# A change to a kernel

A Trainium2 kernel in raw Bass. Each change is traced through the code before it is run; then its result is given, and at the end why.

## The inputs

From the reference program:

~~~python
kernel_name = 'mk_vit_tower_postln_d1_tok_img256_r4_0890c2'
~~~

The reference program's inputs, by name, type and shape:

~~~text
x: float32 [128, 64, 64, 64]
L0_tok_ln_q_w: float32 [64]
L0_tok_ln_q_b: float32 [64]
L0_tok_Wq: float32 [64, 64]
L0_tok_ln_kv_w: float32 [64]
L0_tok_ln_kv_b: float32 [64]
L0_tok_Wkv: float32 [128, 64]
L0_tok_proj_w: float32 [64, 64]
L0_tok_proj_b: float32 [64]
L0_attn_w_qkv: float32 [64, 192]
L0_attn_w_proj: float32 [64, 64]
L0_attn_b_proj: float32 [64]
L0_attn_slopes: float32 [8]
L0_ffn_router_w: float32 [8, 64]
L0_ffn_w1: float32 [8, 64, 64]
L0_ffn_b1: float32 [8, 64]
L0_ffn_w2: float32 [8, 64, 64]
L0_ffn_b2: float32 [8, 64]
~~~

## The kernel

This version passes the check below. Parts that the changes do not touch are left out, as marked.

~~~python
from contextlib import ExitStack
import concourse.bass as bass
from concourse import mybir
ALU = mybir.AluOpType
ACT = mybir.ActivationFunctionType
AX = mybir.AxisListType.X
F32 = mybir.dt.float32
F16 = mybir.dt.float16
I32 = mybir.dt.int32
def vit_tower_kernel(nc, x, ln_q_w, ln_q_b, Wq, ln_kv_w, ln_kv_b, Wkv, proj_w, proj_b,
                     w_qkv, w_proj, b_proj, slopes, router_w, w1, b1, w2, b2, out):
    P = 128
    B, C, HH, WW = x.shape
# ... lines 14 to 17 left out
    D = C // HEADS
    E = router_w.shape[0]
    SL = 2 * HEADS
    UNITS = B
    TOK_SCALE = float(C) ** -0.5
    ATT_SCALE = float(D) ** -0.5
    EPS = 1e-5
    WS = 64.0
# ... lines 26 to 29 left out
    def done(i, r, lag, per, plus=0):
# ... lines 31 to 35 left out
    def pairs(i, r, back, per=1):
# ... lines 37 to 41 left out
    def chain(eng, sem, base):
        n = [0]
        def link(ins):
            n[0] += 1
            ins.then_inc(sem, 1)
            eng.wait_ge(sem, base + n[0])
        return link, n
# ... lines 49 to 59 left out
    with ExitStack() as ctx:
        def sb(name, shape, dt=F32):
            return ctx.enter_context(nc.sbuf_tensor(name, shape, dt))
        def sem(name):
            return ctx.enter_context(nc.semaphore(name))
        ps = ctx.enter_context(nc.psum_tensor("ps", [P, 8, 512], F32))
        psf = ps[:].rearrange("p b c -> p (b c)")
        KB = ps[:, 0, :]
        CB = ps[:, 1, :]
        VB = ps[:, 2, :]
        SCB = [ps[:, 3, :], ps[:, 4, :]]
        SB = ps[:, 5, :]
        B6 = ps[:, 6, :]
        B7 = ps[:, 7, :]
# ... lines 74 to 81 stand in the diff
        w_ckv = sb("w_ckv", [P, 3 * P])
        selk = sb("selk", [P, TG])
        selv = sb("selv", [P, TG])
        selbk = sb("selbk", [P, SL])
        w_qc = sb("w_qc", [P, 2 * P])
# ... lines 87 to 89 left out
        w_ap = sb("w_ap", [P, P])
        bp_row = sb("bp_row", [P, P])
        bv_col = sb("bv_col", [P, 1])
        pb_col = sb("pb_col", [P, 1])
        decay = sb("decay", [P, HEADS, P])
# ... lines 95 to 100 stand in the diff
            sm = sb1("sm", [P, SL * P])
            cat = sm[:, 0:4 * P].rearrange("p (j c) -> p j c", j=4)
# ... lines 103 to 111 left out
            pos = sb1("pos", [P, 3])
# ... lines 113 to 146 left out
            VW = 4 * D + D
# ... lines 148 to 158 left out
            s_zero = sem("s_zero")
            s_pool0 = sem("s_pool0")
            s_set = sem("s_set")
            s_dve0 = sem("s_dve0")
# ... lines 163 to 211 left out
            oT_done = sem("oT_done")
            pr_done = sem("pr_done")
# ... lines 214 to 219 stand in the diff
            def row(ap, n):
# ... lines 221 to 227 stand in the diff
                    (rows[0:64, 2, :], Wkv[64:128, :]), (rows[64:128, 2, :], Wkv[64:128, :]),
                    (rows[0:64, 3, :], proj_w), (rows[64:128, 3, :], proj_w),
# ... lines 230 to 242 left out
                for dst, src in todo:
                    sp.dma_start(dst, src).then_inc(ld_w, 16)
                assert len(todo) == LOADS
                def load(i, r):
                    sp.wait_ge(v_pe, done(i, r, 4, ST))
                    for b in range(ST):
                        sp.dma_start(xb[:, r, b * PX // ST:(b + 1) * PX // ST].rearrange("p (a w) -> p a w", w=WW),
                                     xr[r // 2, r % 2, b, bass.ds(i, 1)].rearrange("o p a w -> (o p) a w")).then_inc(
# ... lines 251 to 256 stand in the diff
            @block.tensor
            def _(pe):
                pe.wait_ge(s_dve0, 1)
# ... lines 260 to 262 left out
                nc.tensor.transpose(ps[:, 1, 2 * P:3 * P], qd_tok[:], ident[:]).then_inc(s_pe0, 1)
                pe.wait_ge(s_dve0, 2)
                def step(i, r):
                    s = r % 2
                    o = 1 - s
                    W = 4 * D
                    def selected():
                        if there(i, r, 1):
# ... lines 271 to 279 left out
                            mm.then_inc(sel_pe, 1)
                    def turned():
                        if there(i, r, 1):
                            pe.wait_ge(sev_done, done(i, r, 1, 1))
                            pe.wait_ge(den_done, done(i, r, 2, 1))
                            sv = ssb[:].rearrange("p (t d) -> p d t", d=ST)
                            for d in range(ST):
                                nc.tensor.transpose(SB[:, d * P:(d + 1) * P], sv[:, d, :], ident[:])
                            nc.tensor.matmul(sgr[:, :, 25:26], qqT[:, o, :], selbk[:], start=True,
                                             stop=True).then_inc(tr_pe, 1)
# ... lines 290 to 421 left out
            def _(act):
# ... lines 423 to 429 left out
                def step(i, r):
# ... lines 431 to 503 left out
                    if there(i, r, -1):
                        act.wait_ge(tq_pe, done(i, r, -1, 1))
                        nc.scalar.activation(qqT[:, o, :], B6[:, 0:P], ACT.Identity,
                                             bias=bq_c[:, 0:1]).then_inc(qq_done, 1)
                    centred(3)
                    if there(i, r, 2):
                        act.wait_ge(agT_pe, done(i, r, 2, 1))
                        act.wait_ge(pj_done, done(i, r, 3, 1))
                        nc.scalar.activation(aggT[:], B6[:, 0:P], ACT.Identity, bias=bv_col[:, 0:1],
                                             scale=1.0 / WS).then_inc(agT_ev, 1)
                    if there(i, r, 1):
                        act.wait_ge(s3_done, done(i, r, 1, 1))
                        nc.scalar.activation(sgr[:, :, 0:SL], sgr[:, :, 0:SL], ACT.Exp,
                                             scale=TOK_SCALE / WS).then_inc(ex_done, 1)
                    values(3)
                units(act, step)
            @block.gpsimd
# ... lines 521 to 533 stand in the diff
                    link(nc.gpsimd.memset(blockmask[64 * m:64 * m + 64, 64 * m:64 * m + 64], 1.0))
# ... lines 535 to 537 left out
                def step(i, r):
                    s = r % 2
                    o = 1 - s
                    if there(i, r, 2):
# ... lines 542 to 545 left out
                        for j in range(4):
                            at = slice(j * W4 * D, (j + 1) * W4 * D)
# ... lines 548 to 552 left out
                        for j in range(2):
                            pool.wait_ge(pv_ch, done(i, r, 2, ST, j - 1))
                            nc.gpsimd.tensor_tensor(pv[:, j * 4 * P:(j + 1) * 4 * P], pv[:, j * 4 * P:(j + 1) * 4 * P],
                                                    pv[:, (j + 2) * 4 * P:(j + 3) * 4 * P],
                                                    ALU.add).then_inc(pv_done, 1)
# ... lines 558 to 585 left out
            def _(dve):
# ... lines 587 to 623 left out
                link(V.tensor_scalar(w_qc[:, P:2 * P], w_ckv[:, 0:P], 1.0 / N, None, ALU.mult))
                link(V.tensor_copy(w_avki[:, 2 * P:3 * P], w_ckv[:, 0:P]))
                for t in (w_ap, bp_row):
                    th = t[:].rearrange("p (m c) -> p m c", c=C)
# ... lines 628 to 634 stand in the diff
                link(V.tensor_scalar(w_qc[:, 0:P], w_qc[:, 0:P], 1.0 / N, None, ALU.mult))
                link(V.tensor_scalar(w_ckv[:, P:3 * P], w_ckv[:, P:3 * P], WS, None, ALU.mult))
                link(V.tensor_copy(qdec[:], ps[:, 1, 2 * P:3 * P]))
                V.tensor_tensor(decay[:], decay[:], tril[:].unsqueeze(1).to_broadcast([P, HEADS, P]),
                                ALU.mult).then_inc(s_dve0, 1)
                dve.wait_ge(s_dve0, 2)
                def heads(ap):
                    return ap.rearrange("p (m c) -> p m c", c=C)
                def step(i, r):
# ... lines 644 to 726 left out
                    if there(i, r, 1):
# ... lines 728 to 732 left out
                        V.tensor_tensor(sn, sn, sb2[:].unsqueeze(1).to_broadcast([P, N, SL]),
                                        ALU.add).then_inc(s3_done, 1)
# ... lines 735 to 742 left out
                    if there(i, r, 1):
# ... lines 744 to 747 left out
                        V.tensor_reduce(den[:], sn.rearrange("p n j -> p j n"), AX, ALU.add).then_inc(den_done, 1)
                        dve.wait_ge(den_done, done(i, r, 1, 1))
                        link(V.reciprocal(rden[:], den[:]))
                        assert n[0] == 5
# ... lines 752 to 781 stand in the diff
            y2 = sb2("y2", [P, 4 * P])
# ... lines 783 to 802 stand in the diff
            gelu_done = sem("gelu_done")
            bc_done = sem("bc_done")
            hc_done = sem("hc_done")
            dn_done = sem("dn_done")
# ... lines 807 to 812 stand in the diff
            out_done = [sem("out_done0"), sem("out_done1")]
            UB = [ps[:, 0:2, :], ps[:, 2:4, :]]
# ... lines 815 to 886 stand in the diff
                            sp.dma_start(out[bass.ds(i * 8 + 4 * s + 2 * a, 2), c * P:(c + 1) * P, :].rearrange(
                                "m p d -> p m d"), outb[:, s, k * P:(k + 1) * P].rearrange(
                                "p (m d) -> p m d", m=2)).then_inc(out_done[s], 16)
                with sp.Fori(0, G // 2) as i:
                    store(i, 0)
# ... lines 892 to 1149 stand in the diff
        'L0_ffn_router_w', 'L0_ffn_w1', 'L0_ffn_b1', 'L0_ffn_w2', 'L0_ffn_b2']
# ... lines 1151 to 1168 left out
~~~

## The check

Each version is built for the chip and then run in the instruction-level simulator with its race detector on. The run must end, and the outputs must be finite and agree with the reference within bounds. A version can fail by a data race, a semaphore race, a deadlock, NaN or inf, wrong values, a read of memory that it has not written, or a refusal by the build. The simulator fills memory that was never written with NaN and refuses most reads of bytes that still belong to an earlier tile. The race detector takes semaphore waits and drains, with what follows from them, as order. Queue order serves between TensorE's matmuls and transposes, except in the row-tile case below; on another engine it does not order a compute instruction's write after an earlier compute instruction's read, whatever the distance. It also counts as data races, when nothing orders them, two engines on one PSUM bank and 32-partition quadrant, reads included; two matmuls from different row tiles of one tiling mode into one bank and quadrant; and two Pool instructions in which different Q7 cores both read or both write the same 16 partitions, the cores being counted from each operand's start partition. A wait on an engine's compute instruction covers its earlier compute instructions. Most reads of SBUF or PSUM bytes last written under another tensor's name are refused, padding included.

## Change 1, to the kernel above

~~~diff
--- before.py
+++ after.py
@@ -74,8 +74,6 @@
         TG = 4 * ST * 2
         sgr = SB.rearrange("p (n w) -> p n w", w=TG)
         ident = sb("ident", [P, P])
-        centre2 = sb("centre2", [P, P])
-        ones = sb("ones", [P, P])
         blockmask = sb("blockmask", [P, P])
         headmask = sb("headmask", [P, SL])
         hm4 = sb("hm4", [P, 4])
@@ -95,6 +93,12 @@
         kdec = sb("kdec", [P, HEADS])
         qdec = sb("qdec", [P, P])
         h1 = sb("h1", [P, UNITS, P])
+        w1p = sb("w1p", [P, E // 2, P])
+        w2p = sb("w2p", [P, E // 2, C])
+        rt = sb("rt", [P, 2 * E])
+        b1p = sb("b1p", [P, E // 2])
+        b2v = sb("b2v", [P, P])
+        ld2 = sem("ld2")
         with ExitStack() as early:
             def sb1(name, shape, dt=F32):
                 return early.enter_context(nc.sbuf_tensor(name, shape, dt))
@@ -214,6 +218,7 @@
             lt_done = sem("lt_done")
             h1_done = sem("h1_done")
             LOADS = 24
+            LOADS2 = 2 * (4 * (E // 2) + 1 + 2)
             block = early.enter_context(nc.Block())
             xr = x.rearrange("(i q n) c (s a b) w -> q s b i (n c) a w", q=2, n=2, s=2, b=ST)
             NL = ST
@@ -221,7 +226,7 @@
                 return ap.unsqueeze(0).to_broadcast([P, n])
             @block.sync
             def _(sp):
-                sp.wait_ge(s_zero, 8)
+                sp.wait_ge(s_zero, 9)
                 todo = [
                     (rows[0:64, 0, :], Wq), (rows[64:128, 0, :], Wq),
                     (rows[0:64, 1, :], Wkv[0:64, :]), (rows[64:128, 1, :], Wkv[0:64, :]),
@@ -251,6 +256,19 @@
                                          x_in[r], 16)
                 for r in range(4):
                     load(0, r)
+                late_todo = []
+                for m in range(2):
+                    h = slice(64 * m, 64 * m + 64)
+                    for p in range(E // 2):
+                        late_todo += [(w1p[h, p, 0:C], w1[2 * p, :, :]), (w1p[h, p, C:P], w1[2 * p + 1, :, :]),
+                                      (w2p[h, p, :], w2[2 * p + m, :, :]), (b1p[h, p:p + 1], b1[2 * p + m, :].unsqueeze(1))]
+                    late_todo += [(rt[h, m * E:(m + 1) * E], router_w.rearrange("e c -> c e"))]
+                    for hl in range(2):
+                        at = 32 * m + hl * E
+                        late_todo += [(b2v[at:at + E, h], b2)]
+                assert len(late_todo) == LOADS2
+                for dst, src in late_todo:
+                    sp.dma_start(dst, src, allow_slow_non_contiguous=True).then_inc(ld2, 16)
                 with sp.Fori(1, UNITS // 4) as i:
                     for r in range(4):
                         load(i, r)
@@ -521,13 +539,14 @@
             def _(pool):
                 for t in (w_aq, w_ap, w_avki, vpad, ident, blockmask):
                     nc.gpsimd.memset(t[:], 0.0).then_inc(s_zero, 1)
-                nc.gpsimd.memset(ones[:], 1.0).then_inc(s_zero, 1)
+                for t in (rt, b2v):
+                    nc.gpsimd.memset(t[:], 0.0).then_inc(s_zero, 1)
                 nc.gpsimd.memset(headmask[:], 1.0).then_inc(s_zero, 1)
                 nc.gpsimd.iota(diffi[:], pattern=[[1, P]], base=0, channel_multiplier=-1).then_inc(s_pool0, 1)
                 nc.gpsimd.iota(posi[:], pattern=[[0, 1]], base=0, channel_multiplier=1).then_inc(s_pool0, 1)
                 link, n = chain(pool, s_pool0, 2)
                 pool.wait_ge(s_pool0, 2)
-                pool.wait_ge(s_zero, 8)
+                pool.wait_ge(s_zero, 9)
                 link(nc.gpsimd.affine_select(out=ident[:], in_=ident[:], compare_op=ALU.not_equal, fill=1.0, base=0,
                                              pattern=[[-1, P]], channel_multiplier=1))
                 for m in range(2):
@@ -628,7 +647,7 @@
                     link(V.tensor_reduce(col[:, 4:6], th, AX, ALU.add))
                     link(V.tensor_scalar(col[:, 6:8], col[:, 4:6], -1.0 / C, None, ALU.mult))
                     link(V.tensor_tensor(th, th, col[:, 6:8].unsqueeze(2).to_broadcast([P, 2, C]), ALU.add))
-                V.tensor_scalar(centre2[:], w_ckv[:, 0:P], 2.0, None, ALU.mult).then_inc(s_dve0, 1)
+                V.tensor_copy(pos[:, 2:3], pos[:, 1:2]).then_inc(s_dve0, 1)
                 dve.wait_ge(s_pe0, 1)
                 for j, dst in ((0, w_qc[:, 0:P]), (1, w_ckv[:, 2 * P:3 * P]), (2, w_ckv[:, P:2 * P]), (3, w_pj[:])):
                     link(V.tensor_tensor(dst, ps[:, 0, j * P:(j + 1) * P], blockmask[:], ALU.mult))
@@ -752,30 +771,27 @@
                 units(dve, step)
         G = UNITS // 4
         NP = E // 2
+        T = 8
         with ExitStack() as late:
             def sb2(name, shape, dt=F32):
                 return late.enter_context(nc.sbuf_tensor(name, shape, dt))
-            w1p = sb2("w1p", [P, NP, P])
-            w2p = sb2("w2p", [P, NP, C])
-            rt = sb2("rt", [P, 2 * E])
-            b1p = sb2("b1p", [P, NP])
-            b2v = sb2("b2v", [P, 4, P])
-            b2h = sb2("b2h", [P, 4, P], F16)
-            b2l = sb2("b2l", [P, 4, P], F16)
-            selj = sb2("selj", [P, 8 * E])
-            sel = sb2("sel", [P, 8 * E, C], F16)
+            b2h = sb2("b2h", [P, P], F16)
+            b2l = sb2("b2l", [P, P], F16)
+            selj = sb2("selj", [P, E])
+            sel = sb2("sel", [P, E, C], F16)
             ident16 = sb2("ident16", [P, P], F16)
-            lg = sb2("lg", [P, 2 * UNITS, E])
-            ra = sb2("ra", [P, 2 * UNITS, E])
-            rb = sb2("rb", [P, 2 * UNITS, E])
-            comb = sb2("comb", [P, 2 * UNITS, E])
-            cmb = sb2("cmb", [P, G, 2, 8 * E], F16)
-            r1 = sb2("r1", [P, 2 * UNITS])
-            r2 = sb2("r2", [P, 2 * UNITS])
+            wst = sb2("wst", [P, 2, NP])
+            lg = sb2("lg", [P, 2, T, E])
+            ra = sb2("ra", [P, T, E])
+            rb = sb2("rb", [P, T, E])
+            rest = sb2("rest", [P, T, E])
+            comb = sb2("comb", [P, T, E])
+            cmb = sb2("cmb", [P, 2, 4, 64], F16)
+            top = sb2("top", [P, 8, T])
             rank = sb2("rank", [P, E])
             st = sb2("st", [P, 2, 4 * P])
-            tokT = sb2("tokT", [P, 2, 4 * P])
-            cbT = sb2("cbT", [P, 2, P], F16)
+            tokT = sb2("tokT", [P, 4, 4 * P])
+            cbT = sb2("cbT", [P, 2, 4 * P], F16)
             hid = sb2("hid", [P, 4, 2, 4 * P])
             yT = sb2("yT", [P, 4 * P])
             y = sb2("y", [P, 2, 4 * P])
@@ -783,20 +799,18 @@
             nst = sb2("nst", [P, 4, 8])
             yrs2 = sb2("yrs2", [P, 2, 8])
             outb = sb2("outb", [P, 2, 4 * P])
-            ld2 = sem("ld2")
             z2 = sem("z2")
-            st_a = sem("st_a")
-            tr_a = sem("tr_a")
-            tv_a = sem("tv_a")
+            w_ch = sem("w_ch")
+            w_set = sem("w_set")
+            st_b = sem("st_b")
+            tr_t = sem("tr_t")
+            ev_t = sem("ev_t")
             lg_pe = sem("lg_pe")
             lg_done = sem("lg_done")
             rt_ch = sem("rt_ch")
-            rt_sub = sem("rt_sub")
-            rt_exp = sem("rt_exp")
+            gap_done = sem("gap_done")
+            th_done = sem("th_done")
             comb_done = sem("comb_done")
-            st_b = sem("st_b")
-            tr_t = sem("tr_t")
-            ev_t = sem("ev_t")
             tr_c = sem("tr_c")
             ev_c = sem("ev_c")
             up_done = sem("up_done")
@@ -807,6 +821,7 @@
             ev_yt = sem("ev_yt")
             tr_y = sem("tr_y")
             ev_y = sem("ev_y")
+            add_done = sem("add_done")
             sq_done = sem("sq_done")
             y_ch = sem("y_ch")
             y_done = sem("y_done")
@@ -815,72 +830,61 @@
             BB = [ps[:, 4, :], ps[:, 5, :]]
             YB = ps[:, 6, :]
             TB = ps[:, 7, :]
-            def gdone(i, s, lag, per, plus=0):
+            RCH = 17
+            YCH = 10
+            def gdone(i, r, lag, per, plus=0):
                 if isinstance(i, int):
-                    return max(0, max(0, min(G, 2 * i + s - lag + 1)) * per + plus)
-                return i * (2 * per) + (s - lag + 1) * per + plus
-            def gthere(i, s, lag):
-                return not isinstance(i, int) or 0 <= 2 * i + s - lag < G
+                    return max(0, max(0, min(G, 4 * i + r - lag + 1)) * per + plus)
+                return i * (4 * per) + (r - lag + 1) * per + plus
+            def gthere(i, r, lag):
+                return not isinstance(i, int) or 0 <= 4 * i + r - lag < G
             def groups(eng, step):
-                for i in (0, 1):
-                    step(i, 0)
-                    step(i, 1)
-                with eng.Fori(2, G // 2 - 1) as i:
-                    step(i, 0)
-                    step(i, 1)
-                step(G // 2 - 1, 0)
-                step(G // 2 - 1, 1)
-                step(G // 2, 0)
+                step(-1, 1)
+                step(-1, 2)
+                step(-1, 3)
+                for r in range(4):
+                    step(0, r)
+                with eng.Fori(1, G // 4 - 1) as i:
+                    for r in range(4):
+                        step(i, r)
+                for r in range(4):
+                    step(G // 4 - 1, r)
+                step(G // 4, 0)
+                step(G // 4, 1)
             block2 = late.enter_context(nc.Block())
-            LOADS2 = 8 + 4 * NP + 16
             @block2.gpsimd
             def _(pool):
-                for t in (rt, b2v):
-                    nc.gpsimd.memset(t[:], 0.0).then_inc(z2, 1)
+                nc.gpsimd.memset(cmb[:], 0.0).then_inc(z2, 1)
                 for e in range(E):
                     nc.gpsimd.memset(rank[:, e:e + 1], float(E - e)).then_inc(z2, 1)
-                def stage(i, s):
-                    pool.wait_ge(tr_t, gdone(i, s, 2, 1))
-                    nc.gpsimd.tensor_copy(st[:, s, :].rearrange("p (k c) -> p k c", c=P),
-                                          h1[:, bass.ds(i * 8 + 4 * s, 4), :]).then_inc(st_b, 1)
-                def step(i, s):
+                def tokens_of(i, r, ahead):
+                    return h1[:, bass.ds(i * 16 + 4 * (r + ahead), 4), :]
+                def step(i, r):
+                    s = r % 2
                     o = 1 - s
-                    if gthere(i, s, -2):
-                        stage(i + 1, s)
-                    if gthere(i, s, 1):
-                        pool.wait_ge(ev_y, gdone(i, s, 1, 1))
-                        pool.wait_ge(y_ch, gdone(i, s, 2, 10, -9))
+                    if gthere(i, r, -3):
+                        pool.wait_ge(tr_t, gdone(i, r, -1, 1))
+                        nc.gpsimd.tensor_copy(st[:, o, :].rearrange("p (k c) -> p k c", c=P),
+                                              tokens_of(i, r, 3)).then_inc(st_b, 1)
+                    if gthere(i, r, 2):
+                        pool.wait_ge(y_ch, gdone(i, r, 2, YCH))
+                        pool.wait_ge(out_done[s], 64 * (2 * i + (r - 2) // 2))
+                        nc.gpsimd.tensor_tensor(
+                            outb[:, s, :].rearrange("p (t c) -> p t c", c=C),
+                            y[:, s, :].rearrange("p (t c) -> p t c", c=C),
+                            yrs2[:, s, :].unsqueeze(2).to_broadcast([P, T, C]), ALU.mult).then_inc(y_done, 1)
+                    if gthere(i, r, 1):
+                        pool.wait_ge(ev_y, gdone(i, r, 1, 1))
+                        yv = y[:, o, :].rearrange("p (k c) -> p k c", c=P)
+                        nc.gpsimd.tensor_tensor(yv, yv, tokens_of(i, r, -1), ALU.add).then_inc(add_done, 1)
+                        pool.wait_ge(add_done, gdone(i, r, 1, 1))
+                        pool.wait_ge(y_ch, gdone(i, r, 2, YCH, 1 - YCH))
                         nc.gpsimd.tensor_tensor(y2[:], y[:, o, :], y[:, o, :], ALU.mult).then_inc(sq_done, 1)
-                        pool.wait_ge(y_ch, gdone(i, s, 1, 10))
-                        pool.wait_ge(out_done[o], 64 * (i - 1 if s == 0 else i))
-                        nc.gpsimd.tensor_tensor(
-                            outb[:, o, :].rearrange("p (t c) -> p t c", c=C),
-                            y[:, o, :].rearrange("p (t c) -> p t c", c=C),
-                            yrs2[:, o, :].unsqueeze(2).to_broadcast([P, 8, C]), ALU.mult).then_inc(y_done, 1)
-                pool.wait_ge(lg_done, G)
-                stage(0, 0)
-                stage(0, 1)
                 groups(pool, step)
             @block2.sync
             def _(sp):
-                sp.wait_ge(z2, 2 + E)
-                todo = []
-                for m in range(2):
-                    r = slice(64 * m, 64 * m + 64)
-                    for p in range(NP):
-                        todo += [(w1p[r, p, 0:C], w1[2 * p, :, :]), (w1p[r, p, C:P], w1[2 * p + 1, :, :])]
-                        todo += [(w2p[r, p, :], w2[2 * p + m, :, :]),
-                                 (b1p[r, p:p + 1], b1[2 * p + m, :].unsqueeze(1))]
-                    todo += [(rt[r, m * E:(m + 1) * E], router_w.rearrange("e c -> c e"))]
-                    for hl in range(2):
-                        for k in range(4):
-                            at = hl * 64 + k * 2 * E + m * E
-                            todo += [(b2v[at:at + E, k, r], b2)]
-                assert len(todo) == 2 * (4 * NP + 1 + 8)
-                for dst, src in todo:
-                    sp.dma_start(dst, src, allow_slow_non_contiguous=True).then_inc(ld2, 16)
                 def store(i, s):
-                    sp.wait_ge(y_done, gdone(i, s, 0, 1))
+                    sp.wait_ge(y_done, i * 2 + (s + 1))
                     for a in range(2):
                         for c in range(2):
                             k = 2 * a + c
@@ -892,258 +896,234 @@
                     store(i, 1)
                 for s in range(2):
                     sp.wait_ge(out_done[s], G // 2 * 64)
-            LOADS2 = 2 * (4 * NP + 1 + 8)
             @block2.tensor
             def _(pe):
                 pe.wait_ge(ld2, 16 * LOADS2)
-                def logits(i, s):
-                    o = 1 - s
-                    if gthere(i, s, 0):
-                        pe.wait_ge(st_a, gdone(i, s, 0, 1))
-                        pe.wait_ge(tv_a, gdone(i, s, 2, 1))
+                def turn_tokens(i, r):
+                    if gthere(i, r, -2):
+                        pe.wait_ge(st_b, gdone(i, r, -2, 1))
+                        pe.wait_ge(lg_done, gdone(i, r, -1, 1))
+                        pe.wait_ge(ev_c, gdone(i, r, 0, 1))
+                        pe.wait_ge(ev_y, gdone(i, r, 2, 1))
                         for k in range(4):
-                            mm = nc.tensor.transpose(ps[:, s, k * P:(k + 1) * P], st[:, s, k * P:(k + 1) * P],
+                            mm = nc.tensor.transpose(TB[:, k * P:(k + 1) * P], st[:, r % 2, k * P:(k + 1) * P],
                                                      ident[:])
-                        mm.then_inc(tr_a, 1)
-                    if gthere(i, s, 1):
-                        pe.wait_ge(tv_a, gdone(i, s, 1, 1))
-                        pe.wait_ge(lg_done, gdone(i, s, 3, 1))
+                        mm.then_inc(tr_t, 1)
+                def logits(i, r):
+                    if gthere(i, r, -2):
+                        pe.wait_ge(ev_t, gdone(i, r, -2, 1))
                         for k in range(4):
-                            mm = nc.tensor.matmul(ps[:, 2 + o, k * 2 * E:(k + 1) * 2 * E],
-                                                  tokT[:, o, k * P:(k + 1) * P], rt[:], start=True, stop=True)
+                            mm = nc.tensor.matmul(TB[:, k * 2 * E:(k + 1) * 2 * E],
+                                                  tokT[:, (r + 2) % 4, k * P:(k + 1) * P], rt[:], start=True, stop=True)
                         mm.then_inc(lg_pe, 1)
-                groups(pe, logits)
-                def turn_tokens(i, s):
-                    pe.wait_ge(st_b, gdone(i, s, 0, 1))
-                    pe.wait_ge(ev_c, gdone(i, s, 1, 1))
-                    pe.wait_ge(ev_y, gdone(i, s, 3, 1))
-                    for k in range(4):
-                        mm = nc.tensor.transpose(TB[:, k * P:(k + 1) * P], st[:, s, k * P:(k + 1) * P], ident[:])
-                    mm.then_inc(tr_t, 1)
-                def turn_weights(i, s):
-                    pe.wait_ge(ev_t, gdone(i, s, 0, 1))
-                    nc.tensor.matmul(TB[:, 0:P], cmb[:, bass.ds(2 * i + s, 1), :, :].rearrange(
-                        "p g h j -> p (g h j)"), ident16[:], start=True, stop=True).then_inc(tr_c, 1)
-                def up(i, s, p):
-                    pe.wait_ge(gelu_done, gdone(i, s, 0, NP, p - NP - 1))
-                    if p == 0:
-                        pe.wait_ge(ev_t, gdone(i, s, 0, 1))
-                    for m in range(2):
-                        r = slice(64 * m, 64 * m + 64)
-                        mm = nc.tensor.matmul(UB[p % 2][:, m, :], w1p[r, p, :], tokT[r, s, :], start=True, stop=True)
-                    mm.then_inc(up_done, 1)
-                def spread(i, s, p):
-                    if p == 0:
-                        pe.wait_ge(ev_c, gdone(i, s, 0, 1))
-                    for m in range(2):
-                        pe.wait_ge(hc_done, gdone(i, s, 0, 2 * NP, 2 * p + m - 2 * NP - 1))
+                def turn_weights(i, r):
+                    if gthere(i, r, -1):
+                        if isinstance(i, int) and 4 * i + r == -1:
+                            pe.wait_ge(w_set, 1)
+                        pe.wait_ge(comb_done, gdone(i, r, -1, 1))
+                        pe.wait_ge(lg_done, gdone(i, r, -2, 1))
                         for k in range(4):
-                            j = k * 2 * E + m * E + 2 * p
-                            mm = nc.tensor.matmul(BB[m][:, k * P:(k + 1) * P],
-                                                  sel[:, j:j + 2, :].rearrange("p j c -> p (j c)"),
-                                                  cbT[:, s, :], start=True, stop=True)
-                        mm.then_inc(bc_done, 1)
-                def own(i, s):
-                    pe.wait_ge(ev_yt, gdone(i, s, 1, 1))
-                    nc.tensor.matmul(YB, centre2[:], tokT[:, s, :], start=True, stop=False, skip_group_check=True)
-                    for t in (b2h, b2l):
+                            mm = nc.tensor.matmul(TB[0:64, k * P:(k + 1) * P], cmb[:, 1 - r % 2, k, :], ident16[:],
+                                                  start=True, stop=True)
+                        mm.then_inc(tr_c, 1)
+                def up(i, r, p, ahead=0):
+                    if gthere(i, r, -ahead):
+                        pe.wait_ge(gelu_done, gdone(i, r, -ahead, NP, p - NP - 1))
+                        if p == 0:
+                            pe.wait_ge(ev_t, gdone(i, r, -ahead, 1))
+                        for m in range(2):
+                            h = slice(64 * m, 64 * m + 64)
+                            mm = nc.tensor.matmul(UB[p % 2][:, m, :], w1p[h, p, :], tokT[h, (r + ahead) % 4, :],
+                                                  start=True, stop=True)
+                        mm.then_inc(up_done, 1)
+                def spread(i, r, p):
+                    if gthere(i, r, 0):
+                        if p == 0:
+                            pe.wait_ge(ev_c, gdone(i, r, 0, 1))
+                        for m in range(2):
+                            pe.wait_ge(hc_done, gdone(i, r, 0, 2 * NP, 2 * p + m - 2 * NP - 1))
+                            h = slice(32 * m, 32 * m + 32)
+                            nc.tensor.matmul(BB[m], sel[h, 2 * p:2 * p + 2, :].rearrange("p j c -> p (j c)"),
+                                             cbT[h, r % 2, :], start=True, stop=True).then_inc(bc_done, 1)
+                def bias2(i, r):
+                    if gthere(i, r, 0):
+                        pe.wait_ge(ev_yt, gdone(i, r, 1, 1))
+                        nc.tensor.matmul(YB, b2h[0:64, :], cbT[0:64, r % 2, :], start=True, stop=False,
+                                         skip_group_check=True)
+                        nc.tensor.matmul(YB, b2l[0:64, :], cbT[0:64, r % 2, :], start=False, stop=False,
+                                         skip_group_check=True)
+                def down(i, r, p, back=0):
+                    if gthere(i, r, back):
+                        pe.wait_ge(hc_done, gdone(i, r, back, 2 * NP, 2 * p + 2 - 2 * NP))
+                        for m in range(2):
+                            h = slice(64 * m, 64 * m + 64)
+                            mm = nc.tensor.matmul(YB[h, :], w2p[:, p, :], hid[:, p, m, :], start=False,
+                                                  stop=(p == NP - 1), skip_group_check=True)
+                        mm.then_inc(dn_done, 1)
+                def turn_back(i, r):
+                    if gthere(i, r, 1):
+                        pe.wait_ge(ev_c, gdone(i, r, -1, 1))
+                        pe.wait_ge(ev_yt, gdone(i, r, 1, 1))
                         for k in range(4):
-                            nc.tensor.matmul(YB[:, k * P:(k + 1) * P], t[:, k, :], cbT[:, s, :], start=False,
-                                             stop=False, skip_group_check=True)
-                def down(i, s, p):
-                    pe.wait_ge(hc_done, gdone(i, s, 0, 2 * NP, 2 * p + 2 - 2 * NP))
-                    for m in range(2):
-                        r = slice(64 * m, 64 * m + 64)
-                        mm = nc.tensor.matmul(YB[r, :], w2p[:, p, :], hid[:, p, m, :], start=False,
-                                              stop=(p == NP - 1), skip_group_check=True)
-                    mm.then_inc(dn_done, 1)
-                def turn_back(i, s):
-                    pe.wait_ge(ev_c, gdone(i, s, 0, 1, 2) if not isinstance(i, int) else min(G, 2 * i + s + 3))
-                    pe.wait_ge(ev_yt, gdone(i, s, 0, 1))
-                    for k in range(4):
-                        mm = nc.tensor.transpose(TB[:, k * P:(k + 1) * P], yT[:, k * P:(k + 1) * P], ident[:])
-                    mm.then_inc(tr_y, 1)
-                def step(i, s):
-                    after = (i, 1) if s == 0 else (i + 1, 0)
-                    before = (i - 1, 1) if s == 0 else (i, 0)
-                    here, prev, more = gthere(i, s, 0), gthere(i, s, 1), gthere(i, s, -1)
-                    if here:
-                        up(i, s, 1)
-                    if more:
-                        turn_tokens(*after)
-                    if here:
-                        spread(i, s, 0)
-                    if prev:
-                        down(*before, NP - 1)
-                    if here:
-                        up(i, s, 2)
-                    if more:
-                        turn_weights(*after)
-                    if here:
-                        spread(i, s, 1)
-                        own(i, s)
-                        down(i, s, 0)
-                        up(i, s, 3)
-                        spread(i, s, 2)
-                    if prev:
-                        turn_back(*before)
-                    if here:
-                        down(i, s, 1)
-                    if more:
-                        up(*after, 0)
-                    if here:
-                        spread(i, s, 3)
-                        down(i, s, 2)
-                pe.wait_ge(rt_ch, 13)
-                pe.wait_ge(comb_done, 2)
-                turn_tokens(0, 0)
-                turn_weights(0, 0)
-                up(0, 0, 0)
+                            mm = nc.tensor.transpose(TB[:, k * P:(k + 1) * P], yT[:, k * P:(k + 1) * P], ident[:])
+                        mm.then_inc(tr_y, 1)
+                def step(i, r):
+                    up(i, r, 1)
+                    turn_tokens(i, r)
+                    spread(i, r, 0)
+                    down(i, r, NP - 1, 1)
+                    up(i, r, 2)
+                    logits(i, r)
+                    spread(i, r, 1)
+                    bias2(i, r)
+                    down(i, r, 0)
+                    up(i, r, 3)
+                    turn_weights(i, r)
+                    spread(i, r, 2)
+                    down(i, r, 1)
+                    turn_back(i, r)
+                    up(i, r, 0, 1)
+                    spread(i, r, 3)
+                    down(i, r, 2)
                 groups(pe, step)
             @block2.scalar
             def _(act):
-                def logits(i, s):
-                    o = 1 - s
-                    if gthere(i, s, -1):
-                        act.wait_ge(tr_a, gdone(i, s, 1, 1))
-                        nc.scalar.activation(st[:, o, :].rearrange("p (k c) -> p k c", c=P),
-                                             h1[:, bass.ds(i * 8 + 4 * s + 4, 4), :], ACT.Copy).then_inc(st_a, 1)
-                    if gthere(i, s, 0):
-                        act.wait_ge(tr_a, gdone(i, s, 0, 1))
-                        act.wait_ge(lg_pe, gdone(i, s, 2, 1))
-                        nc.scalar.activation(tokT[:, s, :], ps[:, s, :], ACT.Copy).then_inc(tv_a, 1)
-                    if gthere(i, s, 1):
-                        act.wait_ge(lg_pe, gdone(i, s, 1, 1))
-                        nc.scalar.activation(lg[:, bass.ds(i * 16 + 8 * s - 8, 8), :],
-                                             ps[:, 2 + o, 0:8 * E].rearrange("p (t e) -> p t e", e=E),
+                act.wait_ge(ld2, 16 * LOADS2)
+                def tokens(i, r):
+                    if gthere(i, r, -2):
+                        act.wait_ge(tr_t, gdone(i, r, -2, 1))
+                        nc.scalar.activation(tokT[:, (r + 2) % 4, :], TB, ACT.Copy).then_inc(ev_t, 1)
+                def logits(i, r):
+                    if gthere(i, r, -2):
+                        act.wait_ge(lg_pe, gdone(i, r, -2, 1))
+                        act.wait_ge(comb_done, gdone(i, r, 0, 1))
+                        nc.scalar.activation(lg[:, r % 2, :, :].rearrange("p t e -> p (t e)"), TB[:, 0:T * E],
                                              ACT.Copy).then_inc(lg_done, 1)
-                nc.scalar.activation(st[:, 0, :].rearrange("p (k c) -> p k c", c=P), h1[:, 0:4, :],
-                                     ACT.Copy).then_inc(st_a, 1)
-                groups(act, logits)
-                act.wait_ge(rt_sub, 1)
-                nc.scalar.activation(lg[:], lg[:], ACT.Exp).then_inc(rt_exp, 1)
-                def tokens(i, s):
-                    act.wait_ge(tr_t, gdone(i, s, 0, 1))
-                    nc.scalar.activation(tokT[:, s, :], TB, ACT.Copy).then_inc(ev_t, 1)
-                def weights(i, s):
-                    act.wait_ge(tr_c, gdone(i, s, 0, 1))
-                    nc.scalar.activation(cbT[:, s, :], TB[:, 0:P], ACT.Copy).then_inc(ev_c, 1)
-                def gelu(i, s, p):
-                    act.wait_ge(up_done, gdone(i, s, 0, NP, p + 1 - NP))
-                    act.wait_ge(dn_done, gdone(i, s, 1, NP, p + 1 - NP))
-                    nc.scalar.activation(hid[:, p, :, :], UB[p % 2], ACT.Gelu,
-                                         bias=b1p[:, p:p + 1]).then_inc(gelu_done, 1)
-                def summed(i, s):
-                    act.wait_ge(dn_done, gdone(i, s, 0, NP))
-                    act.wait_ge(tr_y, gdone(i, s, 1, 1))
-                    nc.scalar.activation(yT[:], YB, ACT.Copy).then_inc(ev_yt, 1)
-                def turned(i, s):
-                    act.wait_ge(tr_y, gdone(i, s, 0, 1))
-                    act.wait_ge(y_done, gdone(i, s, 2, 1))
-                    nc.scalar.activation(y[:, s, :], TB, ACT.Copy).then_inc(ev_y, 1)
-                def step(i, s):
-                    after = (i, 1) if s == 0 else (i + 1, 0)
-                    before = (i - 1, 1) if s == 0 else (i, 0)
-                    here, prev, more = gthere(i, s, 0), gthere(i, s, 1), gthere(i, s, -1)
-                    if here:
-                        gelu(i, s, 1)
-                    if more:
-                        tokens(*after)
-                    if prev:
-                        summed(*before)
-                    if here:
-                        gelu(i, s, 2)
-                    if more:
-                        weights(*after)
-                    if here:
-                        gelu(i, s, 3)
-                    if prev:
-                        turned(*before)
-                    if more:
-                        gelu(*after, 0)
-                tokens(0, 0)
-                weights(0, 0)
-                gelu(0, 0, 0)
+                def halves(i, r):
+                    if gthere(i, r, -1):
+                        act.wait_ge(gap_done, gdone(i, r, -1, 1))
+                        act.wait_ge(comb_done, gdone(i, r, 0, 1))
+                        nc.scalar.activation(top[:, 5, :], top[:, 4, :], ACT.Tanh, scale=0.5).then_inc(th_done, 1)
+                def weights(i, r):
+                    if gthere(i, r, -1):
+                        act.wait_ge(tr_c, gdone(i, r, -1, 1))
+                        nc.scalar.activation(cbT[0:64, 1 - r % 2, :], TB[0:64, :], ACT.Copy).then_inc(ev_c, 1)
+                def gelu(i, r, p, ahead=0):
+                    if gthere(i, r, -ahead):
+                        act.wait_ge(up_done, gdone(i, r, -ahead, NP, p + 1 - NP))
+                        act.wait_ge(dn_done, gdone(i, r, 1 - ahead, NP, p + 1 - NP))
+                        nc.scalar.activation(hid[:, p, :, :], UB[p % 2], ACT.Gelu,
+                                             bias=b1p[:, p:p + 1]).then_inc(gelu_done, 1)
+                def summed(i, r):
+                    if gthere(i, r, 1):
+                        act.wait_ge(dn_done, gdone(i, r, 1, NP))
+                        act.wait_ge(tr_y, gdone(i, r, 2, 1))
+                        nc.scalar.activation(yT[:], YB, ACT.Copy, scale=0.5).then_inc(ev_yt, 1)
+                def turned(i, r):
+                    if gthere(i, r, 1):
+                        act.wait_ge(tr_y, gdone(i, r, 1, 1))
+                        act.wait_ge(y_done, gdone(i, r, 3, 1))
+                        nc.scalar.activation(y[:, 1 - r % 2, :], TB, ACT.Copy).then_inc(ev_y, 1)
+                def step(i, r):
+                    gelu(i, r, 1)
+                    tokens(i, r)
+                    summed(i, r)
+                    gelu(i, r, 2)
+                    logits(i, r)
+                    halves(i, r)
+                    gelu(i, r, 3)
+                    weights(i, r)
+                    turned(i, r)
+                    gelu(i, r, 0, 1)
                 groups(act, step)
             @block2.vector
             def _(dve):
                 V = nc.vector
-                dve.wait_ge(z2, 2 + E)
+                dve.wait_ge(z2, 1 + E)
                 dve.wait_ge(ld2, 16 * LOADS2)
-                T = 2 * UNITS
-                link, n = chain(dve, rt_ch, 0)
-                for t, w in ((w2p, NP), (b2v, 2 * 4)):
-                    th = t[:].rearrange("p e (m c) -> p (e m) c", c=C)
-                    link(V.tensor_reduce(r1[:, 0:w], th, AX, ALU.add))
-                    link(V.tensor_scalar(r2[:, 0:w], r1[:, 0:w], -1.0 / C, None, ALU.mult))
-                    link(V.tensor_tensor(th, th, r2[:, 0:w].unsqueeze(2).to_broadcast([P, w, C]), ALU.add))
-                link(V.memset(r1[:], 0.0))
+                link, n = chain(dve, w_ch, 0)
+                for t, w in ((w2p[:], NP), (b2v[:].rearrange("p (m c) -> p m c", c=C), 2)):
+                    link(V.tensor_reduce(wst[:, 0, 0:w], t, AX, ALU.add))
+                    link(V.tensor_scalar(wst[:, 1, 0:w], wst[:, 0, 0:w], -1.0 / C, None, ALU.mult))
+                    link(V.tensor_tensor(t, t, wst[:, 1, 0:w].unsqueeze(2).to_broadcast([P, w, C]), ALU.add))
                 link(V.tensor_copy(b2h[:], b2v[:]))
                 link(V.tensor_tensor(b2l[:], b2v[:], b2h[:], ALU.subtract))
-                link(V.tensor_tensor(selj[:], ident[:, 0:8 * E], ident[:, 8 * E:16 * E], ALU.add))
+                link(V.tensor_tensor(selj[:], ident[:, 0:E], ident[:, E:2 * E], ALU.add))
+                link(V.tensor_tensor(selj[:], selj[:], ident[:, 32:32 + E], ALU.add))
+                link(V.tensor_tensor(selj[:], selj[:], ident[:, 32 + E:32 + 2 * E], ALU.add))
                 link(V.tensor_copy(ident16[:], ident[:]))
-                link(V.tensor_copy(sel[:], selj[:].unsqueeze(2).to_broadcast([P, 8 * E, C])))
-                dve.wait_ge(lg_done, G)
+                V.tensor_copy(sel[:], selj[:].unsqueeze(2).to_broadcast([P, E, C])).then_inc(w_set, 1)
                 def over_e(ap):
                     return ap.unsqueeze(2).to_broadcast([P, T, E])
                 rank_b = rank[:].unsqueeze(1).to_broadcast([P, T, E])
-                link(V.tensor_reduce(r1[:], lg[:], AX, ALU.max))
-                V.tensor_tensor(lg[:], lg[:], over_e(r1[:]), ALU.subtract).then_inc(rt_sub, 1)
-                dve.wait_ge(rt_exp, 1)
-                link(V.tensor_reduce(r1[:], lg[:], AX, ALU.add))
-                link(V.reciprocal(r2[:], r1[:]))
-                link(V.tensor_tensor(lg[:], lg[:], over_e(r2[:]), ALU.mult))
-                def first_largest(src, hot):
-                    link(V.tensor_reduce(r1[:], src, AX, ALU.max))
-                    link(V.tensor_tensor(hot, src, over_e(r1[:]), ALU.is_equal))
-                    link(V.tensor_tensor(hot, hot, rank_b, ALU.mult))
-                    link(V.tensor_reduce(r2[:], hot, AX, ALU.max))
-                    link(V.tensor_tensor(hot, hot, over_e(r2[:]), ALU.is_equal))
-                first_largest(lg[:], ra[:])
-                link(V.scalar_tensor_tensor(comb[:], ra[:], -2.0, lg[:], ALU.mult, ALU.add))
-                first_largest(comb[:], rb[:])
-                link(V.tensor_tensor(ra[:], ra[:], rb[:], ALU.add))
-                link(V.tensor_tensor(lg[:], lg[:], ra[:], ALU.mult))
-                link(V.tensor_reduce(r1[:], lg[:], AX, ALU.add))
-                link(V.tensor_scalar(r1[:], r1[:], 1e-12, None, ALU.max))
-                link(V.reciprocal(r2[:], r1[:]))
-                link(V.tensor_tensor(comb[:], lg[:], over_e(r2[:]), ALU.mult))
-                cg = comb[:].rearrange("p (g t) e -> p g (t e)", t=8)
-                V.tensor_copy(cmb[:, :, 0, :], cg).then_inc(comb_done, 1)
-                dve.wait_ge(comb_done, 1)
-                V.tensor_tensor(cmb[:, :, 1, :], cg, cmb[:, :, 0, :], ALU.subtract).then_inc(comb_done, 1)
-                def weighted(i, s, p):
-                    for m in range(2):
-                        if m == 0:
-                            dve.wait_ge(gelu_done, gdone(i, s, 0, NP, p + 1 - NP))
-                        dve.wait_ge(bc_done, gdone(i, s, 0, 2 * NP, 2 * p + m + 1 - 2 * NP))
-                        V.tensor_tensor(hid[:, p, m, :], BB[m], hid[:, p, m, :], ALU.mult).then_inc(hc_done, 1)
-                def step(i, s):
-                    o = 1 - s
-                    if gthere(i, s, 0):
-                        weighted(i, s, 0)
-                        weighted(i, s, 1)
-                        weighted(i, s, 2)
-                    if gthere(i, s, 1):
-                        YCH = 10
-                        link, n = chain(dve, y_ch, gdone(i, s, 2, YCH))
-                        dve.wait_ge(sq_done, gdone(i, s, 1, 1))
-                        dve.wait_ge(y_done, gdone(i, s, 3, 1))
-                        a, v, t, yy = nst[:, 0, :], nst[:, 1, :], nst[:, 2, :], yrs2[:, o, :]
-                        link(V.tensor_reduce(a, y2[:].rearrange("p (t c) -> p t c", c=C), AX, ALU.add))
-                        link(V.tensor_scalar(v, a, 64.0 / 9.0 / C, 64.0 / 9.0 * EPS, ALU.mult, ALU.add))
-                        link(V.tensor_scalar(yy.bitcast(I32), v.bitcast(I32), -0.5, float(0x5f3759df), ALU.mult,
-                                             ALU.add))
-                        link(V.tensor_tensor(t, yy, yy, ALU.mult))
-                        link(V.tensor_tensor(t, t, v, ALU.mult))
-                        link(V.scalar_tensor_tensor(t, t, -10.0 / 3.0, t, ALU.add, ALU.mult))
-                        link(V.scalar_tensor_tensor(yy, t, 5.0, yy, ALU.add, ALU.mult))
-                        link(V.scalar_tensor_tensor(t, yy, -9.0 / 128.0, yy, ALU.mult, ALU.mult))
-                        link(V.tensor_tensor(t, t, v, ALU.mult))
-                        link(V.scalar_tensor_tensor(yy, t, 1.5, yy, ALU.add, ALU.mult))
-                        assert n[0] == YCH, n
-                    if gthere(i, s, 0):
-                        weighted(i, s, 3)
+                first, at1, second, at2, gap, half, share1, share2 = [top[:, j, :] for j in range(8)]
+                def choose(i, r):
+                    link, n = chain(dve, rt_ch, gdone(i, r, 0, RCH))
+                    l = lg[:, 1 - r % 2, :, :]
+                    dve.wait_ge(lg_done, gdone(i, r, -1, 1))
+                    dve.wait_ge(comb_done, gdone(i, r, 0, 1))
+                    link(V.tensor_reduce(first, l, AX, ALU.max))
+                    link(V.tensor_tensor(ra[:], l, over_e(first), ALU.is_equal))
+                    link(V.tensor_tensor(ra[:], ra[:], rank_b, ALU.mult))
+                    link(V.tensor_reduce(at1, ra[:], AX, ALU.max))
+                    link(V.tensor_tensor(ra[:], ra[:], over_e(at1), ALU.is_equal))
+                    link(V.scalar_tensor_tensor(rest[:], ra[:], -3.0e38, l, ALU.mult, ALU.add))
+                    link(V.tensor_reduce(second, rest[:], AX, ALU.max))
+                    V.tensor_tensor(gap, first, second, ALU.subtract).then_inc(gap_done, 1)
+                    link(V.tensor_tensor(rb[:], rest[:], over_e(second), ALU.is_equal))
+                    link(V.tensor_tensor(rb[:], rb[:], rank_b, ALU.mult))
+                    link(V.tensor_reduce(at2, rb[:], AX, ALU.max))
+                    link(V.tensor_tensor(rb[:], rb[:], over_e(at2), ALU.is_equal))
+                    return link, n
+                def share(i, r, link, n):
+                    dve.wait_ge(th_done, gdone(i, r, -1, 1))
+                    dve.wait_ge(tr_c, gdone(i, r, 1, 1))
+                    link(V.tensor_scalar(share1, half, 0.5, 0.5, ALU.mult, ALU.add))
+                    link(V.tensor_scalar(share2, half, -0.5, 0.5, ALU.mult, ALU.add))
+                    link(V.tensor_tensor(ra[:], ra[:], over_e(share1), ALU.mult))
+                    link(V.tensor_tensor(rb[:], rb[:], over_e(share2), ALU.mult))
+                    link(V.tensor_tensor(comb[:], ra[:], rb[:], ALU.add))
+                    cg = cmb[:, 1 - r % 2, :, :].rearrange("p k (m w) -> p (k m) w", m=2)
+                    link(V.tensor_copy(cg[:, :, 0:E], comb[:]))
+                    assert n[0] == RCH, n
+                    V.tensor_tensor(cg[:, :, E:2 * E], comb[:], cg[:, :, 0:E],
+                                    ALU.subtract).then_inc(comb_done, 1)
+                def weighted(i, r, p):
+                    if gthere(i, r, 0):
+                        dve.wait_ge(gelu_done, gdone(i, r, 0, NP, p + 1 - NP))
+                        for m in range(2):
+                            dve.wait_ge(bc_done, gdone(i, r, 0, 2 * NP, 2 * p + m + 1 - 2 * NP))
+                            V.tensor_tensor(hid[:, p, m, :], BB[m], hid[:, p, m, :], ALU.mult).then_inc(hc_done, 1)
+                def norm(i, r):
+                    s = r % 2
+                    link, n = chain(dve, y_ch, gdone(i, r, 3, YCH))
+                    dve.wait_ge(sq_done, gdone(i, r, 2, 1))
+                    dve.wait_ge(y_done, gdone(i, r, 4, 1))
+                    a, v, t, yy = nst[:, 0, :], nst[:, 1, :], nst[:, 2, :], yrs2[:, s, :]
+                    link(V.tensor_reduce(a, y2[:].rearrange("p (t c) -> p t c", c=C), AX, ALU.add))
+                    link(V.tensor_scalar(v, a, 64.0 / 9.0 / C, 16.0 / 9.0 * EPS, ALU.mult, ALU.add))
+                    link(V.tensor_scalar(yy.bitcast(I32), v.bitcast(I32), -0.5, float(0x5f3759df), ALU.mult,
+                                         ALU.add))
+                    link(V.tensor_tensor(t, yy, yy, ALU.mult))
+                    link(V.tensor_tensor(t, t, v, ALU.mult))
+                    link(V.scalar_tensor_tensor(t, t, -10.0 / 3.0, t, ALU.add, ALU.mult))
+                    link(V.scalar_tensor_tensor(yy, t, 5.0, yy, ALU.add, ALU.mult))
+                    link(V.scalar_tensor_tensor(t, yy, -9.0 / 128.0, yy, ALU.mult, ALU.mult))
+                    link(V.tensor_tensor(t, t, v, ALU.mult))
+                    link(V.scalar_tensor_tensor(yy, t, 1.5, yy, ALU.add, ALU.mult))
+                    assert n[0] == YCH, n
+                def step(i, r):
+                    routed = gthere(i, r, -1)
+                    if routed:
+                        link, n = choose(i, r)
+                    weighted(i, r, 0)
+                    if gthere(i, r, 2):
+                        norm(i, r)
+                    weighted(i, r, 1)
+                    if routed:
+                        share(i, r, link, n)
+                    weighted(i, r, 2)
+                    weighted(i, r, 3)
                 groups(dve, step)
 _INS = ['x', 'L0_tok_ln_q_w', 'L0_tok_ln_q_b', 'L0_tok_Wq', 'L0_tok_ln_kv_w', 'L0_tok_ln_kv_b', 'L0_tok_Wkv',
         'L0_tok_proj_w', 'L0_tok_proj_b', 'L0_attn_w_qkv', 'L0_attn_w_proj', 'L0_attn_b_proj', 'L0_attn_slopes',
~~~

### Trace

1. Hunks.
- `centre2`, `ones` dropped. `w1p, w2p, rt, b1p, b2v, ld2` move to the outer stack.
- Sync: `s_zero` 8→9, expert loads issued in block 1.
- Pool: `ones` memset out, `rt`/`b2v` memsets in.
- DVE: the `centre2` write becomes a `pos` copy that keeps the `s_dve0` increment.
- Late: smaller tiles, `T = 8`, new semaphores.
- Block 2: one pipeline fuses routing and experts. Steps run over (i, r), g = 4i + r; banks 0-3 UB, 4-5 BB, 6 YB, 7 TB.

2. Setup counts. Six memsets, plus `rt`, `b2v` and `headmask`, give 9, matching both `wait_ge(s_zero, 9)`. The expert DMAs follow that wait, so zeros land first. With E = 8, NP = 4 there are 2·(16+1+2) = 38 loads, equal to `LOADS2`; `w1p`, `w2p`, `b1p` get both halves. PE, ACT and DVE each wait `16 * LOADS2`. `cmb` plus eight `rank` memsets give z2 = 9 = `1 + E`.

3. `V.tensor_copy(pos[:, 2:3], pos[:, 1:2])`: does this overwrite something still wanted? The other uses of `pos` are left out, as are any other uses of `ones`. The preceding printed DVE link has been waited on, which orders earlier DVE work. ACT readers cannot be excluded from the print. This remains a residual risk.

4. Step range. (-1,1) is g = -3: Pool copies group 0. g = -2: tokens and logits 0. g = -1: tokens 1, logits 1, weights 0, `up(0,0)`. The loop runs i = 1..G/4-2; at most 4i+3+3 = G-2, so symbolic guards hold. The tail g = G, G+1 finishes `down(G-1,3)`, turn back, norm and the multiply. Every group gets every stage.

5. Bank 7 has four PE writers: tokens(g+2), logits(g+2), weights(g+1), back(g-1). Are they separated? Tokens wait `lg_done` g+2, `ev_c` g+1, `ev_y` g-1, which cover the previous step's evacuations. Logits wait `ev_t` g+3. Weights wait `lg_done` g+3 (or G at the end). Back waits `ev_c` g+2. Each writer waits for the ACT read before it, so neither collision nor overwrite arises.

6. Banks 0-6. `up` waits gelu 4g+p-1, the use two earlier. `spread` waits hc 8g+2p+m-1, the previous use of BB[m]. `bias2` waits `ev_yt` g. Row tiles: `up` m=0,1 write different banks; `spread` uses rows 0-31 into bank 4 and 32-63 into bank 5, so no bank sees two row tiles of a mode. `bias2` has K=64 at row 0 and `down` K=128, different modes with overlapping rows. `bc_done` is raised by both row tiles: could m=1 count for m=0? The Trainium skill's TensorE page says concurrent matmuls complete in program order, so the count is unambiguous.

7. Accumulation: `bias2` starts YB over all 128 rows with `start=True`; b2l and eight `down` matmuls follow without it, and `down(g-1,3)` precedes `bias2(g)`. One group is open in bank 6 at a time.

8. SBUF slots. `st[:, o]` takes g+3 after `tr_t` g+2, so group g+1 is read. `tokT` slot (g+2)%4 was used by g-2, whose `up`s precede `turn_tokens(g+2)` on PE, and ACT waits that transpose. `cbT` slot (g+1)%2: readers of g-1 precede `turn_weights(g+1)`. `hid` p is rewritten after dn 4(g-1)+p+1; for the ahead call, 4g+1. `lg` slot g%2 waits `comb_done` g+1. `cmb` waits `tr_c` g. `y` waits `y_done` g-2, covering g-3. `yrs2` waits g-3, covering g-4. Same-engine reuse of these slots from one group to the next passes through these waits.

9. Routing chain: seven links, unlinked `gap`, four links, then six in `share` make 17 = RCH. `gap` is rewritten only after an earlier `th_done`; `half` only after `comb_done`. `norm` has ten links = YCH. Later link waits cover the unlinked `gap` reads.

10. Output path. Mult(g-2) waits `out_done[s]` at 64·(2i+(r-2)//2); g = 2 gives 0, g = 4 gives 64, g = 5 gives 64. Each slot has four DMAs of 16 per store, so the counts match. The add waits `ev_y` g, squares wait `add_done` g, and y2 reuse waits 10(g-2)+1, the reduce. The store waits 2i+s+1.

11. Cycle? PE step g needs: tokens need Pool's copy from g-1; `spread` 0 needs weights g from step g-1; `turn_weights(g+1)` needs `share` after weighted 1, hence spread 1, which PE has issued; halves need logits(g+2), issued before spread 1. DVE `norm(g-2)` precedes weighted 1 and needs squares from Pool step g-1, which needs ACT `turned` of step g-1 and norm(g-3). Everything points backward or to earlier items in the step. At g = -1: `w_set` comes from DVE before its groups; logits(1) waits `comb_done` 0. No cycle.

12. Never-written reads. `cbT` is written and read on rows 0:64 only. `cmb` columns 16-31 and 48-63 are zeroed, so `TB[0:64]` is fully defined. `sel`, `b2h`, `b2l`, `ident16` are whole and covered by `w_set`, awaited before the first `spread`. `yT`, `y`, `top` rows are written before reading.

13. Values. cbT row 32m + hl·8 + e matches `selj` (columns 0, 8, 32, 40) and b2v `at = 32m + hl*E`. t = 2k+m agrees with `rt` and with the (k m) view. Normalised top-2 softmax weights are sigmoid(gap) = 0.5 + 0.5·tanh(gap/2): correct. Before, YB = 2x + f; now y = x + f/2, and eps goes 64/9→16/9, a quarter: consistent. Dropping the centring needs h1 mean zero. The projection and its bias are centred, and `w_avki[:, 2P:3P]` takes the centring matrix; h1's own write is left out, so this is likely rather than shown.

14. Legality and space. Pool touches SBUF only; matmul pairs match in dtype and start partition (0/32/64). Outer growth is about 2.6 KiB, the late part shrinks, and the total cannot be formed.

15. Nothing printed fails. The riskiest access is bank 7's four-way share, closed by `pe.wait_ge(ev_y, gdone(i, r, 2, 1))` and its neighbours. Unseen remain `pos[:, 2:3]`, `ones` and h1's mean. The forecast is a pass.

Verdict before the run: it passes the check (chance of passing: 80 in 100).

### Result

The version passed the check. It also gave the right result on a Trainium2 chip.

## Why change 1 passed

A near version failed with a data race:

~~~text
PsumBankConflict: PSUM bank conflict (core 0): Activation READ(ps) and the earlier PE WRITE(ps) both use PSUM bank 7, partitions 0-31, and nothing orders them: the earlier instruction is PE instruction #9489 and engine Activation is only synchronized with PE instructions through #9485.
Prior Instruction I-5993 :  PE Matmult out=[dt.float32@ps_set+3968:[[4096, 128], [1, 128]]] in=[dt.float32@ident_set:[[128, 128], [1, 128]], dt.float32@st_set+896:[[1024, 128], [1, 128]]] start_tensor_calc=True stop_tensor_calc=True is_transpose=True tile_size=(128, 128) tile_position=(0, 0)  update:S[tr_t]++1
[cut]
~~~

From that version to this one:

~~~diff
--- before.py
+++ after.py
@@ -903,4 +903,6 @@
                     if gthere(i, r, -2):
                         pe.wait_ge(st_b, gdone(i, r, -2, 1))
+                        pe.wait_ge(lg_done, gdone(i, r, -1, 1))
+                        pe.wait_ge(ev_c, gdone(i, r, 0, 1))
                         pe.wait_ge(ev_y, gdone(i, r, 2, 1))
                         for k in range(4):
~~~

The tightest place is PSUM bank 7: `turn_tokens`, `logits`, `turn_weights` and `turn_back` all write `TB`, and ACT reads it after each. ACT's own waits (`tr_t`, `lg_pe`, `tr_c`, `tr_y`) order a read after its write. Only PE's waits order the next write after that read.

For token transposes in step g, `ev_y` at g-1 suffices once it is positive, from g = 2: `turned` follows `logits` and `weights` on ACT in the preceding step. Before that it waits for 0. Then `pe.wait_ge(lg_done, gdone(i, r, -1, 1))` holds at g = -1 (value 1), and `pe.wait_ge(ev_c, gdone(i, r, 0, 1))` at g = 0 and 1 (values 1 and 2).

The near version lacks these two lines. Its message names a transpose updating `tr_t` from `st_set+896`, slot 1, block 3, with ACT synchronised only through #9485, four instructions before #9489. That fits g = -1: `logits(0)` ends at #9485, then come four transposes while ACT may still copy logits into `lg`. The exact ACT read is likely, since the message is cut.

The rule, two engines on one bank and quadrant need order, is in the check and in the Trainium skill's PSUM page, which reports a hardware error on trn2.

The trace in hindsight. The forecast was right. Step 5 decided it: it listed the four bank 7 writers and the waits `lg_done` g+2, `ev_c` g+1, `ev_y` g-1. Step 15 put the `ev_y` line first and left the rest to "its neighbours". The near version kept that line and still raced, because the count is 0 up to g = 1; the two neighbours are what close the start.

Steps 3 and 13 rested on left-out lines: other uses of `pos` and `ones`, and the mean of `h1`. The pass settles these doubts for the simulator and the correct chip result for the values; space, left open in step 14, is settled by the build. E = 8 in step 2 follows from the printed shape of `L0_ffn_router_w`.

To carry over. When several producers share one PSUM bank in a software pipeline, check each write's wait on the preceding evacuation in the first trips too, where a lagged count is still zero and a wait that suffices later orders nothing.
